# A change to a kernel

A Trainium2 kernel in raw Bass. Each change is traced through the code before it is run; then its result is given, and at the end why.

## The inputs

The reference program's inputs, by name, type and shape:

~~~text
x: float32 [2, 1024, 256]
ctx_1024: float32 [2, 64, 256]
L0_xattn_Wq: float32 [256, 256]
L0_xattn_bq: float32 [256]
L0_xattn_Wk: float32 [256, 256]
L0_xattn_bk: float32 [256]
L0_xattn_Wv: float32 [256, 256]
L0_xattn_bv: float32 [256]
L0_ffn_Wq: float32 [256, 512]
L0_ffn_Wkv: float32 [256, 1024]
L0_ffn_Ws: float32 [256, 8]
L0_ffn_Wo: float32 [8, 64, 256]
L0_ffn_bo: float32 [8, 256]
~~~

## The kernel

This version passes the check below. Parts that the changes do not touch are left out, as marked.

~~~python
from contextlib import ExitStack
import concourse.bass as bass
from concourse import mybir
P = 128
F32 = mybir.dt.float32
F32R = mybir.dt.float32r
ALU = mybir.AluOpType
ACT = mybir.ActivationFunctionType
AX = mybir.AxisListType
LN_EPS = 1e-5
TOP_K = 3
def build(nc, x, ctx_in, wq1, bq1, wk1, bk1, wv1, bv1, wq2, wkv2, ws2, wo2, bo2, out):
    B, T, C = x.shape
    KEYS = ctx_in.shape[1]
    H, DH, _ = wo2.shape
    HD = H * DH
    CC = C // P
    NT = T // P
    G = B * NT
    U = B * H
    SCALE = float(DH) ** -0.5
    HALF = 512
    NH = T // HALF
    ONES = DH
    VLO = DH + 2
    VW = 2 * DH + 2
    NPH = 4
    LAG = 2
    FIRST_MAX, GATES_AT = 6, 8
    MAX_AT = {1: ((), (0,)), 2: ((), (1,)), 3: ((2,), (3,)), 4: ((), (4,)), 5: ((5,), (6,)), 6: ((), (7,))}
    assert B == 2 and C == CC * P and B * KEYS == P and 2 * DH == P and U * NT == P and NT == 8
    base_d = nc.dram_tensor("base_d", (P, G, C), F32, kind="Internal").ap()
    v_d = nc.dram_tensor("v_d", (B, H, P, NT * DH), F32, kind="Internal").ap()
    gate_d = nc.dram_tensor("gate_d", (P, P), F32, kind="Internal").ap()
    weight_d = nc.dram_tensor("weight_d", (B, T), F32, kind="Internal").ap()
    with ExitStack() as top:
        sem_names = {}
        def sem(name):
            sem_names[name] = top.enter_context(nc.semaphore(name))
            return sem_names[name]
        def sb(name, shape, dt=F32, stack=top):
            return stack.enter_context(nc.sbuf_tensor(name, shape, dt))
# ... lines 43 to 62 left out
        def overlay(*stages):
            widest, got = 0, []
            for named in stages:
                size = sum(w * 4 for _, w in ((n, _width(s)) for n, s, _ in named))
                widest = max(widest, size)
                with ExitStack() as own:
                    got.append([sb(n, s, d, own) for n, s, d in named])
            sb(f"room{len(rooms)}", [P, widest // 4])
            rooms.append(widest)
            return got
        def _width(shape):
            n = 1
            for s in shape[1:]:
                n *= s
            return n
# ... lines 78 to 110 left out
        psS = top.enter_context(nc.psum_tensor("psS", [P, 2, T], F32))
        psM = top.enter_context(nc.psum_tensor("psM", [P, T], F32))
        psO = top.enter_context(nc.psum_tensor("psO", [P, T], F32))
        def bank(n):
            return psS[:, n // 2, (n % 2) * HALF:(n % 2 + 1) * HALF]
        def pair_bank(g):
            r = g // 2 % 4
            whole = bank(2 + r) if r < 2 else psO[:, (r - 2) * HALF:(r - 1) * HALF]
            return whole[:, g % 2 * C:(g % 2 + 1) * C]
        def final_half(g):
            if g < NT:
                return psM[:, (g % 2) * HALF:(g % 2) * HALF + C]
            banks = (bank(0), bank(1), bank(2), bank(3), psO[:, 0:HALF], psO[:, HALF:2 * HALF], psM[:, 0:HALF], psM[:, HALF:2 * HALF])
            return banks[g - NT][:, 0:C]
# ... lines 125 to 182 left out
        qk_hi_kept = sem("qk_hi_kept")
        qk_lo_kept = sem("qk_lo_kept")
        stacks_free = sem("stacks_free")
        pairs_set = sem("pairs_set")
        rest_set = sem("rest_set")
        v_fetched = sem("v_fetched")
        v_split = sem("v_split")
# ... lines 190 to 218 left out
        def unit(h, b):
            return B * h + b
        block = top.enter_context(nc.Block())
        @block.sync
        def _(sp):
# ... lines 224 to 236 left out
            sp.dma_start(wv_raw[:, :, :], wkv_heads[:, :, HD:2 * HD]).then_inc(wv_landed, 16)
            def fetch_wqk(h):
                if not (isinstance(h, int) and h == 0):
                    sp.wait_ge(wqk_split, 2 * h)
                sp.dma_start(wqk_raw[:, :, 0:DH], wq_heads[:, :, bass.ds(h * DH, DH)]).then_inc(wqk_landed, 16)
                sp.dma_start(wqk_raw[:, :, DH:2 * DH], wkv_heads[:, :, bass.ds(h * DH, DH)]).then_inc(wqk_landed, 16)
            def stack_qk(v, b):
                sp.wait_ge(stacks_free, v + 1)
                sp.wait_ge(qk_lo_kept, v + 1)
                hi, lo = qk_hi[b], qk_lo[b]
                for dst, src in ((kk[b][0:DH, :], hi[DH:P, :]), (kk[b][DH:P, :], hi[DH:P, :]),
                                 (qq[b][0:DH, :], hi[0:DH, :]), (qq[b][DH:P, :], lo[0:DH, :])):
                    sp.dma_start(dst.bitcast(F32), src.bitcast(F32)).then_inc(pairs_set, 16)
                for dst, src in ((k1[b][0:DH, :], lo[DH:P, :]), (qm[b][0:DH, :], hi[0:DH, :])):
                    sp.dma_start(dst.bitcast(F32), src.bitcast(F32)).then_inc(rest_set, 16)
            def fetch_v(v, h, b):
                if not (isinstance(v, int) and v == 0):
                    sp.wait_ge(v_split, 2 * v)
                sp.dma_start(v_raw[:, :, :], v_d[b, bass.ds(h, 1)].rearrange("a p (t d) -> p (a t) d", d=DH)).then_inc(v_fetched, 16)
            def set_max(v, b):
                sp.wait_ge(max_split, 2 * (v + 1))
                for part in range(2):
                    sp.dma_start(qm[b][DH + part:DH + part + 1, :].bitcast(F32).rearrange("a (t p) -> a t p", p=P),
                                 neg_max[:, part, :].bitcast(F32)).then_inc(max_set, 16)
            def weigh(w, b):
                first = isinstance(w, int) and w == 0
                if not first:
                    sp.wait_ge(weight_done, w)
                sp.dma_start(gate[:, :], gate_d[bass.ds(w * NT, NT), :]).then_inc(gate_fetched, 16)
                sp.wait_ge(num_kept, w + 1)
                sp.dma_start(den[:, :], num[DH:DH + 1, :].rearrange("a (t p) -> a t p", p=P)).then_inc(den_moved, 16)
                sp.wait_ge(weight_done, w + 1)
                sp.dma_start(weight_d[b].rearrange("(t p) -> t p", p=P), weight[:, :]).then_inc(weight_stored, 16)
                sp.wait_ge(weight_stored, 16 * (w + 1))
                sp.dma_start(wide[:, :], weight_d[b:b + 1, :].broadcast_to([DH, T])).then_inc(wide_fetched, 16)
            def store_out(w, h, b):
                sp.wait_ge(out_split, 3 * (w + 1))
                for part, src in enumerate((o_hi, num)):
                    sp.dma_start(o_st[part * DH:(part + 1) * DH, b, bass.ds(h, 1), :].bitcast(F32).rearrange("p a t -> p (a t)"),
                                 src[0:DH, :].bitcast(F32)).then_inc(o_set, 16)
            fetch_wqk(0)
            stack_qk(0, 0)
            sp.wait_ge(gate_row, 1)
            sp.dma_start(gate_d, g_unitT[:, :]).then_inc(gate_stored, 16)
            sp.wait_ge(gate_stored, 16)
            sp.dma_start(logits[:, :].rearrange("h (g i) -> h g i", i=P),
                         gate_d.rearrange("(h g) i -> h g i", h=H)).then_inc(gates_back, 16)
            set_max(0, 0)
            for i in range(2):
                sp.wait_ge(v_stored[i], 16 * G // 2)
            fetch_v(0, 0, 0)
            sp.wait_ge(base_done, NT)
            sp.dma_start(base_d, x_sb[:, :, :]).then_inc(base_stored, 16)
            def head(h, first=False, last=False):
                for b in range(B):
                    u = unit(h, b)
                    if not (last and b == B - 1):
                        stack_qk(u + 1, (b + 1) % B)
                        fetch_v(u + 1, h + (b + 1) // B, (b + 1) % B)
                    if b == 0 and not last:
                        fetch_wqk(h + 1)
                    if not first:
                        if isinstance(h, int) and h == 1 and b == 0:
                            sp.wait_ge(base_stored, 16)
                        store_out(u - 2, h - 1, b)
                    if not (first and b == 0):
                        weigh(u - 1, (b + 1) % B)
                    if not (last and b == B - 1):
                        set_max(u + 1, (b + 1) % B)
            head(0, first=True)
            with sp.Fori(1, H - 1) as h:
                head(h)
            head(H - 1, last=True)
            sp.wait_ge(qk_done, U)
            for part in range(2):
                sp.dma_start(wo_raw[part * DH:(part + 1) * DH, :, :], wo2.rearrange("h d c -> d h c")).then_inc(wo_landed, 16)
            sp.dma_start(base0[:, :, :], base_d[:, 0:NT, :]).then_inc(base_fetched, 16)
            store_out(U - B, H - 1, 0)
            sp.wait_ge(lo_done, NT * U)
            sp.dma_start(base1[:, :, :], base_d[:, NT:G, :]).then_inc(base_fetched, 16)
            weigh(U - 1, (U - 1) % B)
            store_out(U - 1, H - 1, B - 1)
            for g in range(G):
                sp.wait_ge(final_done, g + 1)
                sp.dma_start(out_tiles[:, g, :], (base0, base1)[g // NT][:, g % NT, :]).then_inc(out_stored, 16)
            sp.wait_ge(out_stored, 16 * G)
        @block.gpsimd
        def _(pool):
# ... lines 325 to 327 left out
            nc.gpsimd.memset(zero[:, :], 0.0).then_inc(consts_set, 1)
            pool.wait_ge(consts_set, 3)
            nc.gpsimd.affine_select(out=ident[:, :], in_=ident[:, :], compare_op=ALU.not_equal, fill=1.0,
                                    base=0, pattern=[[-1, P]], channel_multiplier=1).then_inc(consts_done, 1)
            nc.gpsimd.affine_select(out=before[:, :, :], in_=before[:, :, :], compare_op=ALU.is_gt, fill=0.0,
                                    base=0, pattern=[[1, H], [-1, H]], channel_multiplier=0).then_inc(consts_done, 1)
            for b in range(B):
                last = nc.gpsimd.memset(v_st[b][:, :, ONES:ONES + 2].bitcast(F32), 1.0)
            last.then_inc(consts_done, 1)
            def round_to(dst, src):
                return nc.gpsimd.tensor_tensor(dst, src, zero[:, :].unsqueeze(2).broadcast_to(src.shape), ALU.add)
            def split_wqk(h):
                pool.wait_ge(wqk_landed, 32 * (h + 1))
                if not (isinstance(h, int) and h == 0):
                    pool.wait_ge(qk_done, B * h)
                round_to(wqk_hi[:, :, :], wqk_raw[:, :, :]).then_inc(wqk_split, 1)
                pool.wait_ge(wqk_split, 2 * h + 1)
                nc.gpsimd.tensor_tensor(wqk_lo[:, :, :], wqk_raw[:, :, :], wqk_hi[:, :, :], ALU.subtract).then_inc(wqk_split, 1)
            def split_v(v, b):
                pool.wait_ge(v_fetched, 16 * (v + 1))
                if not (isinstance(v, int) and v < B):
                    pool.wait_ge(pv_done, NT * (v - 1))
                round_to(v_st[b][:, :, 0:DH], v_raw[:, :, :]).then_inc(v_split, 1)
                pool.wait_ge(v_split, 2 * v + 1)
                nc.gpsimd.tensor_tensor(v_st[b][:, :, VLO:VLO + DH], v_raw[:, :, :], v_st[b][:, :, 0:DH],
                                        ALU.subtract).then_inc(v_split, 1)
            def finish(w):
                pool.wait_ge(wide_fetched, 16 * (w + 1))
                if not (isinstance(w, int) and w == 0):
                    pool.wait_ge(o_set, 32 * w)
                nc.gpsimd.tensor_tensor(o_hi[:, :], num[0:DH, :], wide[:, :], ALU.mult).then_inc(out_split, 1)
                pool.wait_ge(out_split, 3 * w + 1)
                nc.gpsimd.tensor_tensor(num[0:DH, :], num[0:DH, :], wide[:, :], ALU.mult).then_inc(out_split, 1)
                pool.wait_ge(out_split, 3 * w + 2)
                nc.gpsimd.tensor_tensor(num[0:DH, :], num[0:DH, :], o_hi[:, :], ALU.subtract).then_inc(out_split, 1)
            def store_v(g):
                pool.wait_ge(v_kept, g + 1)
                pool.dma_start(v_d[g // NT].rearrange("h p (t d) -> p h t d", d=DH)[:, :, g % NT, :],
                               v_stage[:, g % 2, :].rearrange("p (h d) -> p h d", d=DH)).then_inc(v_stored[g % 2], 16)
            nc.gpsimd.memset(bo_raw[:, :], 0.0).then_inc(bo_cleared, 1)
            split_wqk(0)
            pool.wait_ge(small_landed, 48)
            nc.gpsimd.tensor_tensor(ws_hi[:, :, :], ws_raw[:, :, :], zero[:, :].unsqueeze(2).broadcast_to([P, CC, H]),
                                    ALU.add).then_inc(ws_split, 1)
            pool.wait_ge(ws_split, 1)
            nc.gpsimd.tensor_tensor(ws_lo[:, :, :], ws_raw[:, :, :], ws_hi[:, :, :], ALU.subtract).then_inc(ws_split, 1)
            pool.wait_ge(wv_landed, 16)
            round_to(wv_hi[:, :, :], wv_raw[:, :, :]).then_inc(wv_split, 1)
            pool.wait_ge(wv_split, 1)
            nc.gpsimd.tensor_tensor(wv_lo[:, :, :], wv_raw[:, :, :], wv_hi[:, :, :], ALU.subtract).then_inc(wv_split, 1)
            nc.gpsimd.tensor_copy(bo_hi[:, :], bo_raw[:, :]).then_inc(bo_split, 1)
            pool.wait_ge(bo_split, 1)
            nc.gpsimd.tensor_tensor(bo_lo[:, :], bo_raw[:, :], bo_hi[:, :], ALU.subtract).then_inc(bo_split, 1)
            nc.gpsimd.memset(gate_st[:, :].bitcast(F32), 0.0).then_inc(bo_split, 1)
            for g in range(G):
                store_v(g)
            split_v(0, 0)
            def head(h, first=False, last=False):
                for b in range(B):
                    u = unit(h, b)
                    if b == 0 and not last:
                        split_wqk(h + 1)
                    if not (last and b == B - 1):
                        split_v(u + 1, (b + 1) % B)
                    if not (first and b == 0):
                        finish(u - 1)
            head(0, first=True)
            with pool.Fori(1, H - 1) as h:
                head(h)
            head(H - 1, last=True)
        @block.scalar
        def _(act):
            act.wait_ge(ctx_turned, 1)
            act.copy(ctxT[:, :, :], psO[:, 0:C]).then_inc(ctx_kept, 1)
            act.copy(wkT[:, :, :], psO[:, HALF:HALF + CC * C]).then_inc(ctx_kept, 1)
            act.copy(wvT[:, :, :], psM[:, 0:CC * C]).then_inc(ctx_kept, 1)
            act.wait_ge(kv1_done, 1)
            act.copy(kT1[:, :, :], psO[:, 0:C]).then_inc(kv1_kept, 1)
            act.copy(bq_col[:, :], psM[:, HALF:HALF + CC]).then_inc(kv1_kept, 1)
            act.wait_ge(v1_cleared, 1)
            for b in range(B):
                for odd in range(2):
                    act.copy(v1[odd * KEYS:(odd + 1) * KEYS, b, odd, :],
                             psO[b * KEYS:(b + 1) * KEYS, HALF:HALF + C]).then_inc(v1_spread, 1)
            def std(n):
                act.wait_ge(eps_added, n + 1)
                part = rstd[:, (n % B) * NT:(n % B + 1) * NT]
                act.activation(part, part, ACT.Sqrt).then_inc(std_done, 1)
            def keep_xnT(k):
                act.wait_ge(xn_turned, k + 1)
                act.copy(xnT[:, :, 2 * k * P:(2 * k + 2) * P].rearrange("p c (g q) -> p g c q", q=P),
                         bank(k % 4).rearrange("p (g c q) -> p g c q", g=2, c=CC)).then_inc(xnT_kept, 1)
            def keep_xT_hi(k):
                act.wait_ge(xn_turned, G // 2 + k + 1)
                act.copy(xT_hi[:, :, 2 * k * P:(2 * k + 2) * P].rearrange("p c (g q) -> p g c q", q=P),
                         bank(k % 2).rearrange("p (g c q) -> p g c q", g=2, c=CC)).then_inc(xT_hi_kept, 1)
# ... lines 424 to 435 left out
            for b in range(B):
                act.wait_ge(prob1_turned, b + 1)
                act.copy(probT[:, b, :], psO[:, b * HALF:(b + 1) * HALF]).then_inc(probT_kept, 1)
            def keep_qk_hi(z, b):
                act.wait_ge(qk_done, z + 1)
                if not (isinstance(z, int) and z < B):
                    act.wait_ge(pairs_set, 64 * (z - 1))
                    act.wait_ge(rest_set, 32 * (z - 1))
                act.copy(qk_hi[b][:, :], psM[:, :]).then_inc(qk_hi_kept, 1)
            std(2)
            for k in range(G // 4):
                keep_xT_hi(k)
            std(3)
            keep_qk_hi(0, 0)
            for k in range(G // 4, G // 2):
                keep_xT_hi(k)
            for c in range(4):
                act.wait_ge(logits_done, c + 1)
                act.copy(logits[:, c * HALF:(c + 1) * HALF], psO[0:H, (c % 2) * HALF:(c % 2 + 1) * HALF]).then_inc(logits_kept, 1)
            act.wait_ge(logits_turned, 1)
            act.activation(g_exp[:, :, :], psO[:, 0:G * H], ACT.Exp, scale=-1.0).then_inc(gate_exp, 1)
            for g in range(G):
                act.wait_ge(v_done, g + 1)
                if g >= 2:
                    act.wait_ge(v_stored[g % 2], 16 * (g // 2))
                act.copy(v_stage[:, g % 2, :], bank(g % 4)).then_inc(v_kept, 1)
                if g == GATES_AT:
                    act.wait_ge(gate_turned, 1)
                    act.copy(g_unitT[:, :], psO[:, HALF:HALF + P]).then_inc(gate_row, 1)
            keep_qk_hi(1, 1)
            def keep_num(w):
                act.wait_ge(pv_done, NT * (w + 1))
                if not (isinstance(w, int) and w == 0):
                    act.wait_ge(out_split, 3 * w)
                    act.wait_ge(den_moved, 16 * w)
                    act.wait_ge(o_set, 32 * w)
                act.copy(num[:, :], psO[0:DH + 1, :]).then_inc(num_kept, 1)
            def head(h, first=False, last=False):
                for b in range(B):
                    u = unit(h, b)
                    for t in range(NT):
                        act.wait_ge(scores_done, NT * u + t + 1)
                        if not (first and b == 0 and t < 2):
                            act.wait_ge(lo_done, NT * u + t - 1)
                        act.activation(prob[:, t % 2, :], psS[:, t % 2, :], ACT.Exp, scale=SCALE).then_inc(exp_done, 1)
                        act.wait_ge(exp_done, NT * u + t + 1)
                        if not (first and b == 0 and t < NPH):
                            act.wait_ge(pv_done, NT * u + t - NPH + 1)
                        act.copy(prob_hi[:, t % NPH, :], prob[:, t % 2, :]).then_inc(hi_done, 1)
                        if t == 0 and not last:
                            keep_qk_hi(u + 2, b)
                        if t == 1 and not (first and b == 0):
                            keep_num(u - 1)
            head(0, first=True)
            with act.Fori(1, H - 1) as h:
                head(h)
            head(H - 1, last=True)
            keep_num(U - 1)
            act.wait_ge(wo_landed, 32)
            act.copy(wo_hi[:, :, :], wo_raw[:, :, :]).then_inc(wo_split, 1)
        @block.vector
        def _(dve):
            def norm_stats(n):
                for g in range(n % B * NT, (n % B + 1) * NT):
                    if n < B and g % 4 == 0:
                        dve.wait_ge(x_in[g // 4], 16)
                    if n >= B:
                        dve.wait_ge(x1_done, G * (n % B) // B + g % NT + 1)
                    dve.bn_stats(stats[:, g, :], x_sb[:, g, :]).then_inc(stats_done, 1)
                for g in range(n % B * NT, (n % B + 1) * NT):
                    dve.wait_ge(stats_done, NT * n + g % NT + 1)
# ... lines 507 to 510 left out
            def norm_half(n):
                half = slice(n % B * NT, (n % B + 1) * NT)
                dve.wait_ge(std_done, n + 1)
                dve.reciprocal(rstd[:, half], rstd[:, half]).then_inc(rstd_done, 1)
                dve.wait_ge(rstd_done, n + 1)
                for g in range(n % B * NT, (n % B + 1) * NT):
                    dve.tensor_scalar(xn[:, g, :], x_sb[:, g, :], mean_var[:, g, 0:1], rstd[:, g:g + 1],
                                      ALU.subtract, ALU.mult).then_inc(xn_done, 1)
# ... lines 519 to 533 left out
            def weights1(b):
                half = slice(b * NT, (b + 1) * NT)
                dve.wait_ge(exp1_done, b + 1)
                dve.reduce_sum(sum1[:, half], prob1[:, b, :].rearrange("p (t k) -> p t k", k=KEYS), AX.X).then_inc(sum1_done, 1)
                dve.wait_ge(sum1_done, b + 1)
                dve.reciprocal(rsum1[:, half], sum1[:, half]).then_inc(rsum1_done, 1)
            def add_cross(b):
                dve.wait_ge(rsum1_done, b + 1)
                for g in range(b * NT, (b + 1) * NT):
                    dve.wait_ge(out1_done, g // 2 + 1)
                    dve.scalar_tensor_tensor(out=x_sb[:, g, :], in0=pair_bank(g), scalar=rsum1[:, g:g + 1],
                                             in1=x_sb[:, g, :], op0=ALU.mult, op1=ALU.add).then_inc(x1_done, 1)
            def keep_xT_lo(k):
                dve.wait_ge(xT_hi_kept, k + 1)
                view = slice(2 * k * P, (2 * k + 2) * P)
                dve.tensor_tensor(xT_lo[:, :, view].rearrange("p c (g q) -> p g c q", q=P),
                                  bank(k % 2).rearrange("p (g c q) -> p g c q", g=2, c=CC),
                                  xT_hi[:, :, view].rearrange("p c (g q) -> p g c q", q=P),
                                  ALU.subtract).then_inc(xT_lo_kept, 1)
            weights1(0)
            weights1(1)
            add_cross(0)
            norm_stats(2)
            add_cross(1)
            norm_half(2)
            norm_stats(3)
            for k in range(G // 4):
                keep_xT_lo(k)
            norm_half(3)
            def keep_qk_lo(z, b):
                dve.wait_ge(qk_hi_kept, z + 1)
                dve.tensor_tensor(qk_lo[b][:, :], psM[:, :], qk_hi[b][:, :], ALU.subtract).then_inc(qk_lo_kept, 1)
            keep_qk_lo(0, 0)
            for k in range(G // 4, G // 2):
                keep_xT_lo(k)
            def find_max(v, b, t):
                dve.wait_ge(max_scores, NT * v + t + 1)
                dve.reduce_max(row_max[:, b, t:t + 1], psM[:, :], AX.X).then_inc(max_found, 1)
            def split_max(v):
                dve.wait_ge(max_turned, v + 1)
                if not (isinstance(v, int) and v == 0):
                    dve.wait_ge(max_set, 32 * v)
                dve.tensor_scalar(neg_max[:, 0, :], psM[0:NT, 0:P], -1.0, None, ALU.mult).then_inc(max_split, 1)
                dve.wait_ge(max_split, 2 * v + 1)
                dve.scalar_tensor_tensor(out=neg_max[:, 1, :], in0=psM[0:NT, 0:P], scalar=-1.0, in1=neg_max[:, 0, :],
                                         op0=ALU.mult, op1=ALU.subtract).then_inc(max_split, 1)
            dve.wait_ge(gate_exp, 1)
            dve.tensor_scalar(g_exp[:, :, :], g_exp[:, :, :], 1.0, None, ALU.add).then_inc(gate_step, 1)
            dve.wait_ge(gate_step, 1)
            dve.reciprocal(g_sig[:, :, :], g_exp[:, :, :]).then_inc(gate_step, 1)
            dve.wait_ge(gate_step, 2)
            ahead = xn[:, 0:4, :].rearrange("p g c -> p (g c)").rearrange("p (g h k) -> p g h k", h=H, k=H)
            tied = xn[:, 4:8, :].rearrange("p g c -> p (g c)").rearrange("p (g h k) -> p g h k", h=H, k=H)
            other = g_sig[:, :, :].unsqueeze(2).broadcast_to([P, G, H, H])
            own = g_sig[:, :, :].unsqueeze(3).broadcast_to([P, G, H, H])
            dve.wait_ge(xn_turned, G)
            dve.tensor_tensor(ahead, other, own, ALU.is_gt).then_inc(gate_step, 1)
            dve.tensor_tensor(tied, other, own, ALU.is_equal).then_inc(gate_step, 1)
            dve.wait_ge(gate_step, 4)
            dve.wait_ge(consts_done, 4)
            dve.tensor_tensor(tied, tied, before[:, :, :].unsqueeze(1).broadcast_to([P, G, H, H]), ALU.mult).then_inc(gate_step, 1)
            dve.wait_ge(gate_step, 5)
            dve.tensor_tensor(ahead, ahead, tied, ALU.add).then_inc(gate_step, 1)
            dve.wait_ge(gate_step, 6)
            dve.reduce_sum(g_rank[:, :, :], ahead, AX.X).then_inc(gate_step, 1)
            dve.wait_ge(gate_step, 7)
            dve.tensor_scalar(g_rank[:, :, :], g_rank[:, :, :], float(TOP_K), None, ALU.is_lt).then_inc(gate_step, 1)
            dve.wait_ge(gate_step, 8)
            dve.tensor_tensor(g_unit[:, :].rearrange("p (h b t) -> p b t h", b=B, t=NT),
                              g_rank[:, :, :].rearrange("p (b t) h -> p b t h", b=B),
                              g_sig[:, :, :].rearrange("p (b t) h -> p b t h", b=B), ALU.mult).then_inc(gate_step, 1)
            for t in range(NT):
                find_max(0, 0, t)
            split_max(0)
            dve.wait_ge(gates_back, 16)
            dve.wait_ge(bo_split, 3)
            dve.tensor_copy(gate_st[0:H, :], logits[:, :]).then_inc(gate_split, 1)
            dve.wait_ge(gate_split, 1)
            dve.tensor_tensor(gate_st[32:32 + H, :], logits[:, :], gate_st[0:H, :], ALU.subtract).then_inc(gate_split, 1)
            dve.wait_ge(v_done, G)
            dve.memset(k1[1][DH:P, :].bitcast(F32), 1.0)
            dve.memset(qm[1][DH:P, :].bitcast(F32), 0.0).then_inc(stacks_free, 1)
            keep_qk_lo(1, 1)
            for r in range(G // 2):
                dve.wait_ge(bias_done, r + 1)
                two = x_sb[:, 2 * r:2 * r + 2, :]
                dve.tensor_tensor(two, psO[:, (r % 2) * HALF:(r % 2 + 1) * HALF].rearrange("p (g c) -> p g c", c=C),
                                  two, ALU.add).then_inc(base_done, 1)
            def low_part(n, t):
                dve.wait_ge(hi_done, n + 1)
                if not (isinstance(n, int) and n < 2):
                    dve.wait_ge(pv_done, n - 1)
                dve.tensor_tensor(prob_lo[:, t % 2, :], prob[:, t % 2, :], prob_hi[:, t % NPH, :], ALU.subtract).then_inc(lo_done, 1)
            def weigh(w):
                dve.wait_ge(den_moved, 16 * (w + 1))
                dve.reciprocal(rden[:, :], den[:, :]).then_inc(rden_done, 1)
                dve.wait_ge(rden_done, w + 1)
                dve.wait_ge(gate_fetched, 16 * (w + 1))
                if not (isinstance(w, int) and w == 0):
                    dve.wait_ge(weight_stored, 16 * w)
                dve.tensor_tensor(weight[:, :], rden[:, :], gate[:, :], ALU.mult).then_inc(weight_done, 1)
            def head(h, first=False, last=False):
                for b in range(B):
                    u = unit(h, b)
                    more = not (last and b == B - 1)
                    for t in range(NT):
                        ahead, behind = MAX_AT.get(t, ((), ())) if more else ((), ())
                        for m in ahead:
                            find_max(u + 1, (b + 1) % B, m)
                        if not (first and b == 0 and t == 0):
                            low_part(NT * u + t - 1, (t - 1) % NT)
                        for m in behind:
                            find_max(u + 1, (b + 1) % B, m)
                        if t == 0 and not last:
                            keep_qk_lo(u + 2, b)
                        if t == 4 and not (first and b == 0):
                            weigh(u - 1)
                        if t == 7 and more:
                            split_max(u + 1)
            head(0, first=True)
            with dve.Fori(1, H - 1) as h:
                head(h)
            head(H - 1, last=True)
            low_part(NT * U - 1, NT - 1)
            dve.wait_ge(wo_split, 1)
            dve.tensor_tensor(wo_lo[:, :, :], wo_raw[:, :, :], wo_hi[:, :, :], ALU.subtract).then_inc(wo_split, 1)
            weigh(U - 1)
            def finish_tile(g):
                dve.wait_ge(proj_done, g + 1)
                base = (base0, base1)[g // NT]
                src = final_half(g)
                dve.tensor_tensor(base[:, g % NT, :], src, base[:, g % NT, :], ALU.add).then_inc(final_done, 1)
            dve.wait_ge(base_fetched, 32)
            for g in range(NT // 2):
                finish_tile(g)
            dve.wait_ge(wide_fetched, 16 * U)
            dve.tensor_tensor(o_hi[:, :], num[0:DH, :], wide[:, :], ALU.mult).then_inc(out_split, 1)
# ... lines 671 to 676 left out
        def _(pe):
# ... lines 678 to 687 left out
            def turn_xn(n, k):
                pe.wait_ge(xn_done, G * n + 2 * k + 2)
                if n == 0 and k >= 4:
                    pe.wait_ge(xnT_kept, k - 3)
                if n == 1 and k >= 2:
                    pe.wait_ge(xT_lo_kept, k - 1)
                dst = bank(k % 2 if n else k % 4)
                for j in range(2):
                    for cc in range(CC):
                        mm = pe.transpose(dst[:, (j * CC + cc) * P:(j * CC + cc + 1) * P],
                                          xn[:, 2 * k + j, cc * P:(cc + 1) * P], ident[:, :])
                mm.then_inc(xn_turned, 1)
            pe.wait_ge(ctx_kept, 3)
            for dd in range(CC):
                for cc in range(CC):
                    pe.matmul(psO[:, dd * P:(dd + 1) * P], wkT[:, cc, dd * P:(dd + 1) * P], ctxT[:, cc, :],
                              start=(cc == 0), stop=False)
                pe.matmul(psO[:, dd * P:(dd + 1) * P], bk_sb[:, dd * P:(dd + 1) * P], ones_row[:, :],
                          start=False, stop=True)
                pe.matmul(psM[:, HALF + dd:HALF + dd + 1], bq_sb[:, dd * P:(dd + 1) * P], ones_row[:, 0:1],
                          start=True, stop=True)
            for cc in range(CC):
                pe.matmul(psO[:, HALF:HALF + C], ctxT[:, cc, :], wvT[:, cc, :], start=(cc == 0), stop=False)
            pe.matmul(psO[:, HALF:HALF + C], ones_row[:, :], bv_sb[:, :], start=False, stop=True).then_inc(kv1_done, 1)
            for k in range(2):
                turn_xn(0, k)
# ... lines 714 to 725 left out
            for b in range(B):
                pe.wait_ge(xnT_kept, G // 4 * (b + 1))
                keys = slice(b * KEYS, (b + 1) * KEYS)
                pe.matmul(psM[:, b * HALF:(b + 1) * HALF], ones_row[:, :],
                          fold_b[:, keys].unsqueeze(1).broadcast_to([1, NT, KEYS]), start=True, stop=False)
                for t in range(NT):
                    g = b * NT + t
                    for cc in range(CC):
                        mm = pe.matmul(psM[:, b * HALF + t * KEYS:b * HALF + (t + 1) * KEYS],
                                       xnT[:, cc, g * P:(g + 1) * P], foldT[:, cc, keys],
                                       start=False, stop=(t == NT - 1 and cc == CC - 1))
                mm.then_inc(sc1_done, 1)
            pe.wait_ge(v1_spread, 2 * B)
            def out1(b):
                for g in range(b * NT, (b + 1) * NT, 2):
                    if g >= 8:
                        pe.wait_ge(x1_done, g - 6)
                    t = g % NT
                    for odd in range(2):
                        mm = pe.matmul(pair_bank(g + odd), probT[:, b, t // 2 * P:(t // 2 + 1) * P], v1[:, b, odd, :],
                                       start=True, stop=True)
                    mm.then_inc(out1_done, 1)
            for b in range(B):
# ... lines 749 to 756 left out
            for k in range(G // 4):
                turn_xn(1, k)
            def project(z, b):
                for n, (w, xT) in enumerate(((wqk_hi, xT_hi), (wqk_hi, xT_lo), (wqk_lo, xT_hi))):
                    for cc in range(CC):
                        for half in range(NH):
                            mm = pe.matmul(psM[:, half * HALF:(half + 1) * HALF], w[:, cc, :],
                                           xT[:, cc, b * T + half * HALF:b * T + (half + 1) * HALF],
                                           start=(n == 0 and cc == 0), stop=(n == 2 and cc == CC - 1))
                mm.then_inc(qk_done, 1)
            def max_tile(v, b, t):
                for half in range(NH):
                    mm = pe.matmul(psM[:, half * HALF:(half + 1) * HALF], qq[b][:, t * P:(t + 1) * P],
                                   kk[b][:, half * HALF:(half + 1) * HALF], start=True, stop=True)
                mm.then_inc(max_scores, 1)
            def turn_max(v, b):
                pe.wait_ge(max_found, NT * (v + 1))
                pe.transpose(psM[0:NT, 0:P], row_max[:, b, :], ident[:, :]).then_inc(max_turned, 1)
            pe.wait_ge(xT_lo_kept, G // 4)
            pe.wait_ge(wqk_split, 2)
            project(0, 0)
            for k in range(G // 4, G // 2):
                turn_xn(1, k)
            pe.wait_ge(xT_lo_kept, G // 2)
            pe.wait_ge(ws_split, 2)
            for c in range(4):
                if c >= 2:
                    pe.wait_ge(logits_kept, c - 1)
                for n, (w, xT) in enumerate(((ws_hi, xT_hi), (ws_hi, xT_lo), (ws_lo, xT_hi))):
                    for cc in range(CC):
                        mm = pe.matmul(psO[0:H, (c % 2) * HALF:(c % 2 + 1) * HALF], w[:, cc, :], xT[:, cc, c * HALF:(c + 1) * HALF],
                                       start=(n == 0 and cc == 0), stop=(n == 2 and cc == CC - 1))
                mm.then_inc(logits_done, 1)
            pe.wait_ge(wv_split, 2)
            for g in range(G):
                if g >= 4:
                    pe.wait_ge(v_kept, g - 3)
                terms = ((xT_hi, wv_hi), (xT_hi, wv_lo), (xT_lo, wv_hi))
                for n, (xT, w) in enumerate(terms):
                    for cc in range(CC):
                        mm = pe.matmul(bank(g % 4), xT[:, cc, g * P:(g + 1) * P], w[:, cc, :],
                                       start=(n == 0 and cc == 0), stop=(n == 2 and cc == CC - 1))
                mm.then_inc(v_done, 1)
                if g == 0:
                    pe.wait_ge(logits_kept, 4)
                    for j in range(G):
                        mm = pe.transpose(psO[:, j * H:(j + 1) * H], logits[:, j * P:(j + 1) * P], ident[0:H, 0:H])
                    mm.then_inc(logits_turned, 1)
                t = g - FIRST_MAX
                if t == 0:
                    pe.wait_ge(qk_lo_kept, 1)
                    pe.wait_ge(pairs_set, 64)
                if 0 <= t < NT:
                    if t:
                        pe.wait_ge(max_found, t)
                    max_tile(0, 0, t)
                if t == NT:
                    turn_max(0, 0)
                if g == GATES_AT:
                    pe.wait_ge(gate_step, 9)
                    pe.transpose(psO[:, HALF:HALF + P], g_unit[:, :], ident[:, :]).then_inc(gate_turned, 1)
            pe.wait_ge(max_split, 2)
            project(1, 1)
            pe.wait_ge(gate_split, 2)
            pe.wait_ge(gate_row, 1)
            for r in range(G // 2):
                if r >= 2:
                    pe.wait_ge(base_done, r - 1)
                for g in (2 * r, 2 * r + 1):
                    dst = psO[:, (r % 2) * HALF + g % 2 * C:(r % 2) * HALF + (g % 2 + 1) * C]
                    for w in (bo_hi, bo_lo):
                        mm = pe.matmul(dst, gate_st[:, g * P:(g + 1) * P], w[:, :], start=(w is bo_hi), stop=(w is bo_lo))
                mm.then_inc(bias_done, 1)
            pe.wait_ge(v_kept, G)
            def score_tile(u, b, t, first):
                if t == 0:
                    pe.wait_ge(pairs_set, 64 * (u + 1))
                    pe.wait_ge(rest_set, 32 * (u + 1))
                if not (first and t < 2):
                    pe.wait_ge(exp_done, NT * u + t - 1)
                for half in range(NH):
                    pe.matmul(psS[:, t % 2, half * HALF:(half + 1) * HALF], kk[b][:, t * P:(t + 1) * P],
                              qq[b][:, half * HALF:(half + 1) * HALF], start=True, stop=False)
                if t == 0:
                    pe.wait_ge(max_set, 32 * (u + 1))
                for half in range(NH):
                    mm = pe.matmul(psS[:, t % 2, half * HALF:(half + 1) * HALF], k1[b][:, t * P:(t + 1) * P],
                                   qm[b][:, half * HALF:(half + 1) * HALF], start=False, stop=True)
                mm.then_inc(scores_done, 1)
            def pv_tile(w, b, t, between=None):
                if t == 0:
                    pe.wait_ge(v_split, 2 * (w + 1))
                    if isinstance(w, int) and w == 0:
                        pe.wait_ge(base_done, NT)
                    else:
                        pe.wait_ge(num_kept, w)
                pe.wait_ge(lo_done, NT * w + t + 1)
                hi, lo = prob_hi[:, t % NPH, :], prob_lo[:, t % 2, :]
                with_ones, v_lo = v_st[b][:, t, 0:DH + 2], v_st[b][:, t, VLO:VLO + DH]
                for half in range(NH):
                    mm = pe.matmul(psO[0:DH + 2, half * HALF:(half + 1) * HALF], with_ones,
                                   hi[:, half * HALF:(half + 1) * HALF], start=(t == 0), stop=False)
                    if t == NT - 1 - LAG and half == 0:
                        mm.then_inc(stacks_free, 1)
                for half in range(NH):
                    pe.matmul(psO[0:DH, half * HALF:(half + 1) * HALF], v_lo,
                              hi[:, half * HALF:(half + 1) * HALF], start=False, stop=False)
                if between:
                    between()
                for half in range(NH):
                    mm = pe.matmul(psO[0:DH + 2, half * HALF:(half + 1) * HALF], with_ones,
                                   lo[:, half * HALF:(half + 1) * HALF], start=False, stop=(t == NT - 1))
                mm.then_inc(pv_done, 1)
            def head(h, first=False, last=False):
                for b in range(B):
                    u = unit(h, b)
                    more = not (last and b == B - 1)
                    def next_max(tiles):
                        for m in tiles:
                            if m == 0:
                                pe.wait_ge(pairs_set, 64 * (u + 2))
                                if last:
                                    pe.wait_ge(qk_lo_kept, U)
                                else:
                                    pe.wait_ge(qk_lo_kept, u + 3)
                            else:
                                pe.wait_ge(max_found, NT * (u + 1) + m)
                            max_tile(u + 1, (b + 1) % B, m)
                    for t in range(NT):
                        ahead, behind = MAX_AT.get(t, ((), ())) if more else ((), ())
                        if t == 0:
                            if not (first and b == 0):
                                pv_tile(u - 1, (b + 1) % B, NT - LAG)
                            if not last:
                                pe.wait_ge(max_split, 2 * (u + 1))
                                if b == 0:
                                    pe.wait_ge(wqk_split, 2 * (h + 2))
                                project(u + 2, b)
                            score_tile(u, b, t, first and b == 0)
                            continue
                        next_max(ahead)
                        score_tile(u, b, t, first and b == 0)
                        if t == NT - 1 and more:
                            turn_max(u + 1, (b + 1) % B)
                        if t < LAG:
                            if not (first and b == 0):
                                pv_tile(u - 1, (b + 1) % B, NT - LAG + t)
                            next_max(behind)
                        else:
                            pv_tile(u, b, t - LAG, lambda: next_max(behind))
            head(0, first=True)
            with pe.Fori(1, H - 1) as h:
                head(h)
            head(H - 1, last=True)
            for t in range(NT - LAG, NT):
                pv_tile(U - 1, B - 1, t)
            def project_out(g, heads):
                b, t = divmod(g, NT)
                for h in heads:
                    for w in (wo_hi, wo_lo):
                        mm = pe.matmul(final_half(g), o_st[:, b, h, t * P:(t + 1) * P], w[:, h, :],
                                       start=(h == 0 and w is wo_hi), stop=(h == H - 1 and w is wo_lo))
                return mm
            pe.wait_ge(wo_split, 2)
            pe.wait_ge(o_set, 32 * (U - 1))
            for g in range(NT):
                if g >= 2:
                    pe.wait_ge(final_done, g - 1)
# ... lines 925 to 932 left out
_INS = ['x', 'ctx_1024', 'L0_xattn_Wq', 'L0_xattn_bq', 'L0_xattn_Wk', 'L0_xattn_bk', 'L0_xattn_Wv',
        'L0_xattn_bv', 'L0_ffn_Wq', 'L0_ffn_Wkv', 'L0_ffn_Ws', 'L0_ffn_Wo', 'L0_ffn_bo']
def kernel(**inputs):
    import numpy as _np
    import concourse.bacc as _bacc
    from concourse import mybir as _mybir
    from concourse.bass_utils import run_bass_kernel_spmd as _run
    nc = _bacc.Bacc("TRN2", target_bir_lowering=False, num_devices=1)
    arrays, args = {}, []
    for name in _INS:
        a = _np.ascontiguousarray(inputs[name])
        arrays[f"in_{name}_dram"] = a
        args.append(nc.dram_tensor(f"in_{name}_dram", a.shape, _mybir.dt.from_np(a.dtype), kind="ExternalInput").ap())
    shape = inputs['x'].shape
    args.append(nc.dram_tensor("out_0_dram", shape, _mybir.dt.from_np(_np.dtype("float32")), kind="ExternalOutput").ap())
# ... lines 948 to 951 left out
~~~

## The check

Each version is built for the chip and then run in the instruction-level simulator with its race detector on. The run must end, and the outputs must be finite and agree with the reference within bounds. A version can fail by a data race, a semaphore race, a deadlock, NaN or inf, wrong values, a read of memory that it has not written, or a refusal by the build. The simulator fills memory that was never written with NaN and refuses most reads of bytes that still belong to an earlier tile.

## Change 1, to the kernel above

~~~diff
--- before.py
+++ after.py
@@ -275,6 +275,7 @@
                     sp.dma_start(o_st[part * DH:(part + 1) * DH, b, bass.ds(h, 1), :].bitcast(F32).rearrange("p a t -> p (a t)"),
                                  src[0:DH, :].bitcast(F32)).then_inc(o_set, 16)
             fetch_wqk(0)
+            fetch_wqk(1)
             stack_qk(0, 0)
             sp.wait_ge(gate_row, 1)
             sp.dma_start(gate_d, g_unitT[:, :]).then_inc(gate_stored, 16)
@@ -287,14 +288,14 @@
             fetch_v(0, 0, 0)
             sp.wait_ge(base_done, NT)
             sp.dma_start(base_d, x_sb[:, :, :]).then_inc(base_stored, 16)
-            def head(h, first=False, last=False):
+            def head(h, first=False, last=False, ahead=True):
                 for b in range(B):
                     u = unit(h, b)
                     if not (last and b == B - 1):
                         stack_qk(u + 1, (b + 1) % B)
                         fetch_v(u + 1, h + (b + 1) // B, (b + 1) % B)
-                    if b == 0 and not last:
-                        fetch_wqk(h + 1)
+                    if b == 0 and ahead:
+                        fetch_wqk(h + 2)
                     if not first:
                         if isinstance(h, int) and h == 1 and b == 0:
                             sp.wait_ge(base_stored, 16)
@@ -304,9 +305,10 @@
                     if not (last and b == B - 1):
                         set_max(u + 1, (b + 1) % B)
             head(0, first=True)
-            with sp.Fori(1, H - 1) as h:
+            with sp.Fori(1, H - 2) as h:
                 head(h)
-            head(H - 1, last=True)
+            head(H - 2, ahead=False)
+            head(H - 1, last=True, ahead=False)
             sp.wait_ge(qk_done, U)
             for part in range(2):
                 sp.dma_start(wo_raw[part * DH:(part + 1) * DH, :, :], wo2.rearrange("h d c -> d h c")).then_inc(wo_landed, 16)
@@ -381,20 +383,23 @@
             nc.gpsimd.memset(gate_st[:, :].bitcast(F32), 0.0).then_inc(bo_split, 1)
             for g in range(G):
                 store_v(g)
+                if g == 0:
+                    split_wqk(1)
             split_v(0, 0)
-            def head(h, first=False, last=False):
+            def head(h, first=False, last=False, ahead=True):
                 for b in range(B):
                     u = unit(h, b)
-                    if b == 0 and not last:
-                        split_wqk(h + 1)
+                    if b == B - 1 and ahead:
+                        split_wqk(h + 2)
                     if not (last and b == B - 1):
                         split_v(u + 1, (b + 1) % B)
                     if not (first and b == 0):
                         finish(u - 1)
             head(0, first=True)
-            with pool.Fori(1, H - 1) as h:
+            with pool.Fori(1, H - 2) as h:
                 head(h)
-            head(H - 1, last=True)
+            head(H - 2, ahead=False)
+            head(H - 1, last=True, ahead=False)
         @block.scalar
         def _(act):
             act.wait_ge(ctx_turned, 1)
@@ -449,6 +454,7 @@
             keep_qk_hi(0, 0)
             for k in range(G // 4, G // 2):
                 keep_xT_hi(k)
+            keep_qk_hi(1, 1)
             for c in range(4):
                 act.wait_ge(logits_done, c + 1)
                 act.copy(logits[:, c * HALF:(c + 1) * HALF], psO[0:H, (c % 2) * HALF:(c % 2 + 1) * HALF]).then_inc(logits_kept, 1)
@@ -462,7 +468,6 @@
                 if g == GATES_AT:
                     act.wait_ge(gate_turned, 1)
                     act.copy(g_unitT[:, :], psO[:, HALF:HALF + P]).then_inc(gate_row, 1)
-            keep_qk_hi(1, 1)
             def keep_num(w):
                 act.wait_ge(pv_done, NT * (w + 1))
                 if not (isinstance(w, int) and w == 0):
@@ -487,8 +492,9 @@
                         if t == 1 and not (first and b == 0):
                             keep_num(u - 1)
             head(0, first=True)
-            with act.Fori(1, H - 1) as h:
+            with act.Fori(1, H - 2) as h:
                 head(h)
+            head(H - 2)
             head(H - 1, last=True)
             keep_num(U - 1)
             act.wait_ge(wo_landed, 32)
@@ -566,6 +572,7 @@
             keep_qk_lo(0, 0)
             for k in range(G // 4, G // 2):
                 keep_xT_lo(k)
+            keep_qk_lo(1, 1)
             def find_max(v, b, t):
                 dve.wait_ge(max_scores, NT * v + t + 1)
                 dve.reduce_max(row_max[:, b, t:t + 1], psM[:, :], AX.X).then_inc(max_found, 1)
@@ -613,7 +620,6 @@
             dve.wait_ge(v_done, G)
             dve.memset(k1[1][DH:P, :].bitcast(F32), 1.0)
             dve.memset(qm[1][DH:P, :].bitcast(F32), 0.0).then_inc(stacks_free, 1)
-            keep_qk_lo(1, 1)
             for r in range(G // 2):
                 dve.wait_ge(bias_done, r + 1)
                 two = x_sb[:, 2 * r:2 * r + 2, :]
@@ -651,8 +657,9 @@
                         if t == 7 and more:
                             split_max(u + 1)
             head(0, first=True)
-            with dve.Fori(1, H - 1) as h:
+            with dve.Fori(1, H - 2) as h:
                 head(h)
+            head(H - 2)
             head(H - 1, last=True)
             low_part(NT * U - 1, NT - 1)
             dve.wait_ge(wo_split, 1)
@@ -778,6 +785,8 @@
             for k in range(G // 4, G // 2):
                 turn_xn(1, k)
             pe.wait_ge(xT_lo_kept, G // 2)
+            pe.wait_ge(qk_lo_kept, 1)
+            project(1, 1)
             pe.wait_ge(ws_split, 2)
             for c in range(4):
                 if c >= 2:
@@ -804,8 +813,9 @@
                     mm.then_inc(logits_turned, 1)
                 t = g - FIRST_MAX
                 if t == 0:
-                    pe.wait_ge(qk_lo_kept, 1)
+                    pe.wait_ge(qk_lo_kept, 2)
                     pe.wait_ge(pairs_set, 64)
+                    pe.wait_ge(rest_set, 32)
                 if 0 <= t < NT:
                     if t:
                         pe.wait_ge(max_found, t)
@@ -816,7 +826,6 @@
                     pe.wait_ge(gate_step, 9)
                     pe.transpose(psO[:, HALF:HALF + P], g_unit[:, :], ident[:, :]).then_inc(gate_turned, 1)
             pe.wait_ge(max_split, 2)
-            project(1, 1)
             pe.wait_ge(gate_split, 2)
             pe.wait_ge(gate_row, 1)
             for r in range(G // 2):
@@ -905,8 +914,9 @@
                         else:
                             pv_tile(u, b, t - LAG, lambda: next_max(behind))
             head(0, first=True)
-            with pe.Fori(1, H - 1) as h:
+            with pe.Fori(1, H - 2) as h:
                 head(h)
+            head(H - 2)
             head(H - 1, last=True)
             for t in range(NT - LAG, NT):
                 pv_tile(U - 1, B - 1, t)
~~~

### Trace

1. Hunks in order.
- SP prologue: `fetch_wqk(1)` is added after `fetch_wqk(0)`; touches `wqk_raw`, `wqk_landed`, `wqk_split`.
- SP `head`: fetches `h + 2` under `ahead`; the loop is `Fori(1, H - 2)`, with heads H-2 and H-1 peeled.
- Pool: `split_wqk(1)` after `store_v(0)`; in `head`, `split_wqk(h + 2)` at `b == B - 1`, before `split_v`; same peeling.
- ACT and DVE: `keep_qk_hi(1, 1)` and `keep_qk_lo(1, 1)` move to just after the last `keep_xT` pair; peeling.
- PE: `project(1, 1)` moves ahead of the logits, behind `qk_lo_kept >= 1`; at g = 6 the waits become `qk_lo_kept >= 2`, `pairs_set >= 64`, `rest_set >= 32`; peeling.

2. Shapes. `U * NT == P`, NT = 8 and B = 2 give U = 16 and H = 8. The loop covers heads 1 to 5, with 0, 6 and 7 outside. Fetches: 0 and 1 in the prologue, 2 from head 0, 3 to 7 from the loop, none from heads 6 and 7. Splits follow the same list. Every head is fetched and split exactly once, and the largest slice is head 7.

3. Can `fetch_wqk(1)` overwrite raw weights still being read? It waits `wqk_split >= 2`, and the second increment belongs to the low split, which waits for the high split at 1. Both reads of `wqk_raw` are then complete. In general `fetch_wqk(h+2)` waits 2(h+2), the total after split h+1: 4 for fetch 2, 14 for fetch 7. The Trainium skill says of DMA semaphores that only the full count proves landing, and that transfers sharing one semaphore can fill each other's count. Here fetch h+2 starts only after pool passed `wqk_landed >= 32*(h+2)` for head h+1, so the counts never mix.

4. Can a split overwrite weights that a projection still reads? `split_wqk(1)` waits `qk_done >= 2`, so both `project(0,0)` and `project(1,1)` have completed. In head h, `split_wqk(h+2)` waits 2(h+2); PE reaches that count with `project(2h+3, 1)` at t = 0 of unit 2h+1. For h = 0 this is 4, for h = 5 it is 14. PE's `wqk_split >= 2*(h+2)` in head h needs split h+1, which pool made in head h-1, or in the prologue for h = 0. The write-after-read is closed by `qk_done`.

5. Does that half-head shift make a cycle? Pool in unit 2h+1 now stops for PE's projection in the same unit. For that, PE needs `pv_tile(2h, 1-b..)`, whose `v_split` was incremented by pool at unit 2h-1, plus `max_split >= 2(2h+2)`. It also passed `num_kept >= 2h`, meaning `keep_num(2h-1)`, which needs `out_split >= 3(2h-1)`, that is `finish(2h-2)`, in pool's unit 2h-1. All precede the stopped instruction. DVE's `split_max(2h+1)` needs `max_set >= 32(2h+1)`, supplied by `set_max(2h)` on SP in unit 2h-1.
SP at unit 2h stops for split h+1, but its own `stack_qk(2h+1)` just before already required `qk_lo_kept >= 2h+2`, which implies the projections that the split waits for. Pool's earlier `finish(2h-3)` needs `weigh(2h-3)`, issued on SP at unit 2h-2. No edge points forward.

6. Does the prologue order agree across engines? PE: `xT_lo_kept >= 8`, `qk_lo_kept >= 1`, `project(1,1)`, logits. ACT: all `keep_xT_hi`, `keep_qk_hi(1,1)`, logits copies. DVE: all `keep_xT_lo`, `keep_qk_lo(1,1)`, then the gate work. Same sequence, so no cycle. `stack_qk(0,0)` is delayed on SP only until the first split, which pool does before anything needing that stack. `split_wqk(1)` after `store_v(0)` waits for two projections that PE issues before any v matmul, so `v_kept >= 1` and `qk_done >= 2` are both reachable.

7. Is psM safe? `project(1,1)` overwrites banks that ACT and DVE read for z = 0. DVE's `keep_qk_lo` waits `qk_hi_kept`, so `qk_lo_kept >= 1` covers both readers. After it, psM is next written by `max_tile(0,0,0)` at g = 6, behind `qk_lo_kept >= 2`. The logits and v matmuls meanwhile write psO and psS. The Trainium skill warns that two engines touching one PSUM bank and quadrant raise an error; the two waits keep PE off psM while it is read. `project(2,0)` in head 0 waits `max_split >= 2`, after `split_max(0)` has read the transposed maxima.

8. Removing `project(1,1)` after `max_split` also takes a late order away from `stack_qk(1,1)`. It used to need a late `qk_lo_kept = 2`; this is now early. Can its DMAs increment `pairs_set` or `rest_set` while stack 0 is still in flight? It still waits `stacks_free >= 2`. The printed DVE increment follows `split_max(0)`, which follows `max_turned`, which follows PE's waits `pairs_set >= 64` and the new `rest_set >= 32`. PE increments `stacks_free` only in `pv_tile`, later, behind `base_done`. So stack 0's 64 and 32 are complete before stack 1 begins, provided the first increment is not also from a later place; that line is left out. The added rest wait orders the second semaphore too.

9. Does stack 1 now read or overwrite anything early? `qk_hi[1]` and `qk_lo[1]` are complete by `qk_lo_kept >= 2`. `k1[1]` and `qm[1]` memsets precede the `stacks_free` increment. SP also passed `v_stored` for all tiles before reaching it, so the v copies and `v_stage` reads are over. For z = 2, ACT's `pairs_set >= 64` and `rest_set >= 32` protect `qk_hi[0]`; for z = 3 the 128 and 64 protect `qk_hi[1]`.

10. Do `qk_hi[1]` and `qk_lo[1]` exist as free bytes that early? Their previous writes fell after the v phase, behind `dve.wait_ge(v_done, G)` and ACT's v loop; they now fall before it. The `overlay` declarations are left out (kernel partly left out), so whether those two share bytes with a v-phase buffer cannot be decided here. The printed lines show the wait directly before the memsets of `k1[1]` and `qm[1]`, which explains it without `qk_lo[1]`. `qk_hi[0]` and `qk_lo[0]` are written early already. This stays a residual risk.

11. Do peeled heads behave? Head 6 is called with an integer and `last=False`; `unit` gives 12 and 13, and `project(14)`, `project(15)` run under `if not last`. The `isinstance` guards test only small integers, so all waits remain. Head 7 keeps `last=True`. No operand types or engines change: the same GpSimd splits stay in SBUF and no new tensor is created.

12. Weighing. Counts, PSUM reuse and progress all close. The riskiest new access is the early `project(1,1)` into psM, closed by `pe.wait_ge(qk_lo_kept, 1)` before and `qk_lo_kept >= 2` after. The remaining doubt is the hidden placement of `qk_hi[1]` and `qk_lo[1]`, which would show as a data race. The forecast is a pass.

Verdict before the run: it passes the check (chance of passing: 73 in 100).

### Result

The version failed with a semaphore race.

~~~text
SemaphoreRace: SP (I-115) increments semaphore 166:rest_set from 64 to 80 and is not ordered after PE (I-2718)'s wait for it >= 64, which can be met by SP (I-99) (incremented it to 48), SP (I-100) (incremented it to 64) and also by SP (I-100) (incremented it to 64) and this update: on hardware the wait may pass after either.
~~~

## Trying a fix

PE's wait for rest_set >= 64 is `score_tile(1, ...)` at t = 0. Each stack adds 32, so I-99 and I-100 are stack 1, and I-115 is the first rest DMA of `stack_qk(2, 0)`. That stack waits for `stacks_free >= 3` and `qk_lo_kept >= 3`; PE's `next_max` covers only `pairs_set >= 128`. Before the change, `project(2, 0)` needed split 1, whose `fetch_wqk(1)` SP issued behind stack 1; that likely carried the order. Fetching and splitting head 1 in the prologue removes it. Stack 1's rest increments must be known complete before stack 2 is released. PE's m == 0 branch can wait for both semaphores: `pv_tile(u, ...)` at tile 5 raises `stacks_free` later. This covers the loop and peeled heads too.

~~~diff
--- before.py
+++ after.py
@@ -885,4 +885,5 @@
                             if m == 0:
                                 pe.wait_ge(pairs_set, 64 * (u + 2))
+                                pe.wait_ge(rest_set, 32 * (u + 2))
                                 if last:
                                     pe.wait_ge(qk_lo_kept, U)
~~~

At u = 0 the new count is 64, exactly stacks 0 and 1; every later unit adds 32. The wait precedes the `stacks_free` increment that admits stack u + 2, so I-115 follows the increments counted. SP issues rest DMAs directly behind the pair DMAs, without a wait between, so no cycle appears. A second order formerly carried by `fetch_wqk(1)`, or a hidden overlay of `qk_hi[1]` or `qk_lo[1]`, remains the main risk. Chance of passing: 77 in 100.

The patched version passed the check.

The run confirms that the added wait closes the reported race; the patched version was not run on a chip. It cures the fault. It gives up some overlap: `max_tile` for m = 0 reads neither `k1` nor `qm`, yet PE now waits there for their copies. A wait by SP in `stack_qk(v, b)` for `rest_set >= 32 * v`, before its rest copies, is another place, untested.

## Why change 1 failed

For a wait for at least a count, an increment that it did not count is safe when ordered after the wait, or after the increments that the wait counted. Here it was ordered after neither. The Trainium skill's DMA page says that two DMAs in flight on one semaphore can fill each other's count, so a chip could read stale `k1[1]` or `qm[1]`.

The protection that the change removed relied on the completion of a later DMA on SP. The skill's page warns that completion is not first-in, first-out per issuing engine, so a wait on the semaphore itself is the firmer guard.

The trace in hindsight. Step 8 asked the right question for one pair only: "Can its DMAs increment `pairs_set` or `rest_set` while stack 0 is still in flight?" No step repeated the test for stack 1 against stack 2.

Step 3 treated moving `fetch_wqk(1)` as a matter of `wqk_raw` and the `wqk_landed` counts alone and did not ask what its old place after `stack_qk(1, 1)` had ordered. Step 12's "Counts, PSUM reuse and progress all close" was thus too wide.

Step 9 leaned on the same count: it said that for z = 3 "the 128 and 64 protect `qk_hi[1]`". ACT's wait for `rest_set >= 64` follows `project(3, 1)` in unit 1, when stack 2's copies may already be counting, so without the missing order the 64 proved nothing about stack 1's read of `qk_hi[1]`. The doubt of step 10 about `qk_hi[1]` and `qk_lo[1]` did not materialise in the patched version.

To carry over. When a change moves a DMA earlier on its queue, check what its old place ordered, and for each semaphore shared by successive DMA groups test every consecutive pair, first units included: the increments of group n+1 are safe when ordered after the wait for group n, or after the increments that this wait counts.
